# Attention block with shared gated MLP and top-2 routed experts

A Trainium2 kernel in raw Bass, and a series of changes to it. Each change is traced through the code, then its result is given.

The kernel normalises 4096 tokens, makes queries, keys and values, routes each token to two of 12 experts, runs the experts, and then adds attention, a shared gated MLP and the weighted expert rows into `acc`. The expert phase works through 43 tiles of 256 slots. For each tile the sync engine loads the weights into slot `j % 2` of `e1_sb` and `e2_sb`, the scalar and vector engines split the first weights into `e1_hi` and `e1_lo`, and the tensor engine runs `expert_up` for a tile between the `expert_down` steps of the tile before. Every engine has its own instruction stream, and counting semaphores order them; many start with a head start of `RING` = 2, and `e_wlo` with 6, so that the first two users of a two-slot buffer do not wait.

## The inputs

The reference program's inputs, by name, type and shape:

~~~text
L0_attn_x: float32 [8, 512, 128]
L0_attn_W1q: float32 [128, 128]
L0_attn_b1q: float32 [128]
L0_attn_W2q: float32 [128, 128]
L0_attn_b2q: float32 [128]
L0_attn_W1k: float32 [128, 128]
L0_attn_b1k: float32 [128]
L0_attn_W2k: float32 [128, 128]
L0_attn_b2k: float32 [128]
L0_attn_W1v: float32 [128, 128]
L0_attn_b1v: float32 [128]
L0_attn_W2v: float32 [128, 128]
L0_attn_b2v: float32 [128]
L0_attn_ln_w: float32 [128]
L0_attn_ln_b: float32 [128]
L0_ffn_Ws1: float32 [128, 512]
L0_ffn_bs1: float32 [512]
L0_ffn_Ws2: float32 [256, 128]
L0_ffn_bs2: float32 [128]
L0_ffn_We1: float32 [12, 128, 768]
L0_ffn_be1: float32 [12, 768]
L0_ffn_We2: float32 [12, 384, 128]
L0_ffn_be2: float32 [12, 128]
L0_ffn_Wr: float32 [128, 12]
L0_ffn_br: float32 [12]
~~~

## The kernel

This version passes the check below. Parts that the changes do not touch are left out, as marked.

~~~python
import concourse.bass as bass
from concourse import mybir
from contextlib import ExitStack
P = 128
BATCH, SEQ, D = 8, 512, 128
TOKENS = BATCH * SEQ
TPB = SEQ // P
TILES = TOKENS // P
E, TOP = 12, 2
HS, HR = 2 * D, 3 * D
CS, CR = HS // P, HR // P
SLOTS = 256
SUB = SLOTS // P
EXPERT_TILES = (TOP * TOKENS + E * (SLOTS - 1)) // SLOTS
ALL_SLOTS = EXPERT_TILES * SLOTS
SUBTILES = ALL_SLOTS // P
EPS = 1e-5
INV_SCALE = 1.0 / float(128 * 256) ** 0.5
INV_TAU = 1.0 / 1.5
MASKED = -3.0e38
ASSIGN = TOP * TILES
ET = E * TILES
PAIRS = BATCH // 2
E_PAIRS = EXPERT_TILES // 2
CHUNK = 16
INV_STEPS = ASSIGN // CHUNK
RING = 2
C_ID = 0
C_MASK = C_ID + P
C_BEFORE = C_MASK + SEQ
C_REV = C_BEFORE + P
C_TILE = C_REV + ET
C_IOTA = C_TILE + EXPERT_TILES * E
C_TOKEN = C_IOTA + P
C_ALL = C_TOKEN + ASSIGN
B_1 = 0
B_2 = 3
B_S1 = 5
B_ALL = B_S1 + 2 * CS
R_BR = 0
R_B2V = R_BR + E
R_LNW = R_B2V + D
R_LNB = R_LNW + D
R_BS2 = R_LNB + D
R_ALL = R_BS2 + D
W1_ALL = 2 * HR + 2 * CR
W2_ALL = CR * D + D
def block_kernel(nc, x, w1, w2, ws1, ws2, expert1, expert2, wr, consts, bias_cols, bias_rows, out):
    fp32, fp32r, fp16 = mybir.dt.float32, mybir.dt.float32r, mybir.dt.float16
    i32, u32 = mybir.dt.int32, mybir.dt.uint32
    ALU, ACT, AX = mybir.AluOpType, mybir.ActivationFunctionType, mybir.AxisListType
# ... lines 52 to 54 left out
    xn_rows = nc.dram_tensor("xn_rows", [TOKENS, D], fp32, kind="Internal").ap()
    slot_y = nc.dram_tensor("slot_y", [ALL_SLOTS, D], fp32, kind="Internal").ap()
# ... lines 57 to 61 left out
    with ctx:
        def sb(name, shape, dt=fp32):
            return ctx.enter_context(nc.sbuf_tensor(name, shape, dt))
        def sem(name):
            return ctx.enter_context(nc.semaphore(name))
        def sems(*names):
            return [sem(n) for n in names]
# ... lines 69 to 143 left out
        bank = [ctx.enter_context(nc.psum_tensor(f"bank{i}", [P, 512], fp32)) for i in range(8)]
# ... lines 145 to 164 left out
        B_ITEMS, D_ITEMS = 3 * BATCH, CS * BATCH
        SIDE_PAIRS = TILES // 2
        QT = TILES // 4
        HALF = TILES // 2
        block = ctx.enter_context(nc.Block())
        @block.sync
        def _(sp):
# ... lines 172 to 177 left out
            sp.dma_start(brow[:, :], bias_rows).then_inc(bias_in, 16)
            sp.dma_start(bcol[:, :], bias_cols).then_inc(bias_in, 16)
            for n in range(3):
                sp.dma_start(w1_sb[:, n * D:(n + 1) * D], w1[n]).then_inc(w_in, 16)
# ... lines 182 to 192 left out
            def owner_rows(j):
                return ds(sp.value_load(owner[0:1, ds(j, 1)], min_val=0, max_val=E - 1) * P, P)
            def load_first(j, u):
                rows = owner_rows(j)
                sp.wait_ge(e_wlo, CR * (j + 1))
                sp.sem_inc(wait_holder, 1)
                sp.dma_start(e1_sb[:, u, :], expert1_rows[rows, :]).then_inc(e_w1[u], 16)
            def load_second(j, u):
                rows = owner_rows(j)
                sp.wait_ge(e_yev, j + 1)
                sp.sem_inc(wait_holder, 1)
                sp.dma_start(e2_sb[:, u, :], expert2_rows[rows, :]).then_inc(e_w2[u], 16)
            def store(j, u):
                sp.wait_ge(e_yev, j + 1 + RING)
                sp.dma_start(slot_y_tiled[:, ds(j * SUB, SUB), :], ys_sb[:, u, :, :]).then_inc(e_st[u], 16)
            sp.wait_ge(r_owner, 1)
            load_first(0, 0)
            load_first(1, 1)
            sp.wait_ge(a_lo, BATCH + RING)
            load_second(0, 0)
            load_second(1, 1)
            load_first(2, 0)
            with sp.Fori(0, (EXPERT_TILES - 4) // 2) as i:
                for u in range(2):
                    j = 2 * i + 2 + u
                    load_second(j, u)
                    store(j - 2, u)
                    load_first(j + 1, 1 - u)
            for j in range(EXPERT_TILES - 3, EXPERT_TILES):
                load_second(j, j % 2)
                store(j - 2, j % 2)
                if j + 1 < EXPERT_TILES:
                    load_first(j + 1, (j + 1) % 2)
            for j in range(EXPERT_TILES - 2, EXPERT_TILES):
                store(j, j % 2)
            with sp.Fori(0, BATCH) as b:
                sp.wait_ge(f_done, b + 1 + RING)
                sp.dma_start(out_tiled[:, ds(b * TPB, TPB), :], acc[:, ds(b * TPB, TPB), :]).then_inc(stored, 16)
            sp.wait_ge(stored, 16 * BATCH)
        @block.gpsimd
        def _(pool):
            pool.sem_inc(a_lo, RING)
            nc.gpsimd.memset(half_neg[:, :], -0.5).then_inc(set_up, 1)
            nc.gpsimd.memset(ones16[:, :], 1.0).then_inc(set_up, 1)
            nc.gpsimd.memset(zeros16[:, :], 0.0).then_inc(set_up, 1)
            nc.gpsimd.memset(ones_et[:, :], 1.0).then_inc(set_up, 1)
            pool.wait_ge(set_up, 4)
            for h in range(2):
                at = slice(h * HALF, (h + 1) * HALF)
                pool.wait_ge(a_var, h + 1)
                nc.gpsimd.tensor_tensor(x_rstd[:, at], var_eps[:, at], half_neg[:, at], ALU.pow).then_inc(a_rstd, 1)
            with pool.Fori(0, PAIRS) as i:
                for u in range(2):
                    b = 2 * i + u
# ... lines 247 to 252 left out
            def gather_rows(j, u):
                pool.wait_ge(e_tr, j + 1)
                nc.gpsimd.tensor_copy(idx_st[:, u, :], slot_token[:, ds(j * SUB, SUB)]).then_inc(e_idx, 1)
                pool.wait_ge(e_idx, j + 1)
                pool.sem_inc(wait_holder, 1)
                for s in range(SUB):
                    nc.gpsimd.indirect_dma_start(xs_sb[:, u, s, :], None, xn_rows,
                                                 bass.IndirectOffsetOnAxis(ap=idx_st[:, u, s:s + 1], axis=0)).then_inc(e_x[u], 16)
            def prepare(i):
                at = ds(2 * i, 2)
                nc.gpsimd.tensor_tensor(acc[:, at, :], x_all[:, at, :], lnb_bs2[:, :].unsqueeze(1).to_broadcast([P, 2, D]),
                                        ALU.add).then_inc(e_side, 1)
                nc.gpsimd.tensor_tensor(v_all[:, at, :], v_all[:, at, :],
                                        brow[:, R_B2V:R_B2V + D].unsqueeze(1).to_broadcast([P, 2, D]), ALU.add).then_inc(e_side, 1)
            pool.wait_ge(i_map, 1)
            for u in range(2):
# ... lines 269 to 278 left out
            def gather_back(b, u):
                pool.wait_ge(f_done, b + 1)
                nc.gpsimd.tensor_copy(yidx_st[:, u, :, :], slot[:, :, ds(b * TPB, TPB)]).then_inc(f_idx, 1)
                pool.wait_ge(f_idx, b + 1)
                pool.sem_inc(wait_holder, 1)
                for k in range(TOP):
                    for t in range(TPB):
                        nc.gpsimd.indirect_dma_start(y_st[:, u, k, t, :], None, slot_y,
                                                     bass.IndirectOffsetOnAxis(ap=yidx_st[:, u, k, t:t + 1], axis=0)
                                                     ).then_inc(gathered[u], 16)
            pool.wait_ge(e_st[0], 16 * (EXPERT_TILES - E_PAIRS) + 16)
            pool.wait_ge(e_st[1], 16 * E_PAIRS + 16)
            with pool.Fori(0, PAIRS) as i:
# ... lines 292 to 296 left out
        def _(act):
            for s in (a_st, a_hi, b_gelu, b_evac, e_xhi, e_gate, c_on, d_gate):
                act.sem_inc(s, RING)
            for h in range(2):
                act.wait_ge(a_shift, h + 1)
                with act.Fori(h * PAIRS // 2, (h + 1) * PAIRS // 2) as i:
# ... lines 303 to 309 left out
                    for u in range(2):
# ... lines 311 to 313 left out
                        act.wait_ge(a_lo, b + 1)
                        nc.scalar.activation(xnT_st[:, u, :], bank[4 + u][:, :], ACT.Copy).then_inc(a_st, 1)
                        nc.scalar.activation(xT_hi[:, ds(b * SEQ, SEQ)], bank[4 + u][:, :], ACT.Copy).then_inc(a_hi, 1)
            act.wait_ge(w_in, 16 * 8)
            nc.scalar.activation(w1_hi[:, :], w1_sb[:, :], ACT.Copy).then_inc(w_high, 1)
            nc.scalar.activation(ws1_hi[:, :], ws1_sb[:, :], ACT.Copy).then_inc(w_high, 1)
            act.wait_ge(bias_in, 48)
            nc.scalar.mul(qbias[:, :], bcol[:, B_2:B_2 + 1], INV_SCALE).then_inc(w_high, 1)
            act.wait_ge(w_high, 3)
            def gelu(m, n, h):
                act.wait_ge(b_h, m + 1)
                act.wait_ge(b_o, m + 1)
                nc.scalar.activation(h_sb[:, h, :], bank[h][:, :], ACT.Gelu, bias=bcol[:, B_1 + n:B_1 + n + 1]).then_inc(b_gelu, 1)
            def evac(m, b, n, h):
                act.wait_ge(b_o, m + 1 + RING)
                if n == 0:
                    nc.scalar.activation(qT_all[:, ds(b * SEQ, SEQ)], bank[2 + h][:, :], ACT.Identity,
                                         bias=qbias[:, :], scale=INV_SCALE).then_inc(b_evac, 1)
                elif n == 1:
                    nc.scalar.activation(kT_all[:, ds(b * SEQ, SEQ)], bank[2 + h][:, :], ACT.Identity,
                                         bias=bcol[:, B_2 + 1:B_2 + 2]).then_inc(b_evac, 1)
                else:
                    nc.scalar.activation(v_all[:, ds(b * TPB, TPB), :],
                                         bank[2 + h][:, :].rearrange("p (t d) -> p t d", d=D), ACT.Copy).then_inc(b_evac, 1)
            def qkv_pair(i):
                for k in range(6):
                    gelu(6 * i + k, k % 3, k % 2)
                    if k:
                        evac(6 * i + k - 1, 2 * i + (k - 1) // 3, (k - 1) % 3, (k - 1) % 2)
                evac(6 * i + 5, 2 * i + 1, 2, 1)
            qkv_pair(0)
            with act.Fori(1, PAIRS) as i:
                qkv_pair(i)
            act.wait_ge(r_gap, 1)
            nc.scalar.activation(ratio[:, :], gap[:, :], ACT.Exp, scale=INV_TAU).then_inc(r_exp, 1)
            nc.scalar.activation(table_in[:, :], bcol[:, 0:1], ACT.Gelu)
            def weight_high(j, u, pair, c):
                if c == 0:
                    act.wait_ge(e_w1[u], 16 * pair + 16)
                at = slice(c * 2 * P, (c + 1) * 2 * P)
                nc.scalar.activation(e1_hi[:, u, at], e1_sb[:, u, at], ACT.Copy).then_inc(e_whi, 1)
            def rows_high(j, u):
                act.wait_ge(e_tr, j + 1 + RING)
                nc.scalar.activation(xsT_hi[:, u, :], bank[2 + u][:, 0:SLOTS], ACT.Copy).then_inc(e_xhi, 1)
            def expert_gates(j, u, next_pair):
                for c in range(CR):
                    m = CR * j + c
                    g = (CR * u + c) % 2
                    act.wait_ge(e_g, m + 1)
                    act.wait_ge(e_act, m + 1)
                    nc.scalar.activation(egate[:, g, :], bank[4 + g][:, 0:SLOTS], ACT.Gelu,
                                         bias=eb1[:, u, CR + c:CR + c + 1]).then_inc(e_gate, 1)
                    if next_pair is not None:
                        if c == 1:
                            rows_high(j + 1, 1 - u)
                        weight_high(j + 1, 1 - u, next_pair, c)
            for c in range(CR):
                weight_high(0, 0, 0, c)
            rows_high(0, 0)
            expert_gates(0, 0, 0)
            with act.Fori(0, E_PAIRS - 1) as i:
                expert_gates(2 * i + 1, 1, i + 1)
                expert_gates(2 * i + 2, 0, i + 1)
            expert_gates(EXPERT_TILES - 2, 1, E_PAIRS)
            expert_gates(EXPERT_TILES - 1, 0, None)
            def y_scale(b, u):
                act.wait_ge(gathered[u], 16 * TOP * TPB * (b // 2 + 1) if isinstance(b, int) else 16 * TOP * TPB * (turn[0] + 1))
                for k in range(TOP):
                    for t in range(TPB):
                        last = nc.scalar.activation(y_st[:, u, k, t, :], y_st[:, u, k, t, :], ACT.Copy,
                                                    scale=weight[:, k, ds(b * TPB + t, 1)])
                last.then_inc(f_scaled, 1)
            turn = [None]
            act.wait_ge(f_weight, 1)
            act.wait_ge(e_st[0], 16 * (EXPERT_TILES - E_PAIRS) + 16)
            act.wait_ge(e_st[1], 16 * E_PAIRS + 16)
            act.wait_ge(e_side, 2 * SIDE_PAIRS)
            with act.Fori(0, PAIRS) as i:
                turn[0] = i
                for u in range(2):
                    b = 2 * i + u
                    act.wait_ge(c_o, b + 1)
                    nc.scalar.activation(kT_st[:, u, :], kT_all[:, ds(b * SEQ, SEQ)], ACT.Copy).then_inc(c_k, 1)
                for k in range(2 * CS):
                    m = 2 * CS * i + k
# ... lines 399 to 401 left out
                    nc.scalar.activation(gate_sb[:, k % 2, :], bank[4 + k % 2][:, :], ACT.Gelu,
                                         bias=bcol[:, B_S1 + CS + c:B_S1 + CS + c + 1]).then_inc(d_gate, 1)
                    if k == 0:
                        act.wait_ge(c_shift, i + 1)
                        for u in range(2):
                            for t in range(TPB):
                                s = u * TPB + t
                                last = nc.scalar.activation(on_all[:, ds((2 * i + u) * TPB + t, 1), :].rearrange("p a d -> p (a d)"),
                                                            bank[u][:, t * D:(t + 1) * D], ACT.Identity,
                                                            bias=o_shift[:, s:s + 1], scale=o_rstd[:, s:s + 1])
                            last.then_inc(c_on, 1)
                y_scale(2 * i, 0)
                y_scale(2 * i + 1, 1)
        @block.vector
        def _(dve):
            steps = [0]
            def step(ins):
                steps[0] += 1
                ins.then_inc(r_step, 1)
                dve.wait_ge(r_step, steps[0])
            def moments(stats, mean, var, dif, counter, base, made):
                even, odd = stats[:, :, 1], stats[:, :, 4]
                nc.vector.tensor_tensor(mean, even, odd, ALU.add).then_inc(counter, 1)
                nc.vector.tensor_tensor(dif, even, odd, ALU.subtract).then_inc(counter, 1)
                nc.vector.tensor_tensor(var, stats[:, :, 2], stats[:, :, 5], ALU.add).then_inc(counter, 1)
                dve.wait_ge(counter, base + 3)
                nc.vector.tensor_tensor(dif, dif, dif, ALU.mult).then_inc(counter, 1)
                nc.vector.tensor_scalar(var, var, 1.0 / D, EPS, ALU.mult, ALU.add).then_inc(counter, 1)
                nc.vector.tensor_scalar(mean, mean, 0.5, None, ALU.mult).then_inc(counter, 1)
                dve.wait_ge(counter, base + 6)
                nc.vector.scalar_tensor_tensor(var, dif, 0.25, var, ALU.mult, ALU.add).then_inc(made, 1)
            for s in (a_xn, e_act, e_xlo, e_yev, c_mask, d_act, d_acc, f_done):
                dve.sem_inc(s, RING)
            dve.sem_inc(e_wlo, RING * CR)
            for h in range(2):
                for q in (2 * h, 2 * h + 1):
                    dve.wait_ge(x_in[q], 16)
                    with dve.Fori(q * QT // 2, (q + 1) * QT // 2) as t:
                        for s in range(2):
                            last = nc.vector.bn_stats(x_stats[:, ds(2 * t + s, 1), :].rearrange("p a d -> p (a d)"),
                                                      x_all[:, ds(2 * t + s, 1), :].rearrange("p a d -> p (a d)"))
                        last.then_inc(a_stat, 1)
                dve.wait_ge(a_stat, (h + 1) * HALF // 2)
                at = slice(h * HALF, (h + 1) * HALF)
                moments(x_stats[:, at, :], x_mean[:, at], var_eps[:, at], diff[:, at], a_step, 6 * h, a_var)
            for h in range(2):
                at = slice(h * HALF, (h + 1) * HALF)
                dve.wait_ge(a_rstd, h + 1)
                nc.vector.scalar_tensor_tensor(x_shift[:, at], x_mean[:, at], -1.0, x_rstd[:, at], ALU.mult, ALU.mult).then_inc(a_shift, 1)
                with dve.Fori(h * PAIRS // 2, (h + 1) * PAIRS // 2) as i:
                    for u in range(2):
# ... lines 453 to 455 left out
                        for t in range(TPB - 1):
                            last = nc.vector.tensor_scalar(xn_st[:, u, t, :],
                                                           x_all[:, ds(b * TPB + t, 1), :].rearrange("p a d -> p (a d)"),
                                                           x_mean[:, ds(b * TPB + t, 1)], x_rstd[:, ds(b * TPB + t, 1)],
                                                           ALU.subtract, ALU.mult)
                        last.then_inc(a_xn, 1)
            dve.wait_ge(const_in, 16)
            dve.wait_ge(bias_in, 48)
            nc.vector.tensor_copy(before16[:, :], cst[:, C_BEFORE:C_BEFORE + P]).then_inc(cast, 1)
            nc.vector.tensor_copy(iota16[:, :], cst[:, C_IOTA:C_IOTA + P]).then_inc(cast, 1)
            nc.vector.tensor_tensor(lnb_bs2[:, :], brow[:, R_LNB:R_LNB + D], brow[:, R_BS2:R_BS2 + D], ALU.add).then_inc(cast, 1)
            def et(ap):
                return ap.rearrange("p (e t) -> p e t", t=TILES)
            def te(ap):
                return ap.rearrange("p (e t) -> p t e", t=TILES)
            def over_e(ap):
                return ap.unsqueeze(1).to_broadcast([P, E, TILES])
            def over_t(ap):
                return ap.unsqueeze(2).to_broadcast([P, E, TILES])
# ... lines 475 to 478 left out
            for k in range(TOP):
# ... lines 480 to 484 left out
                if k == 0:
                    step(nc.vector.scalar_tensor_tensor(lg2[:, :], choice[:, 0, :], MASKED, lg[:, :], ALU.mult, ALU.add))
                    src = lg2
            nc.vector.tensor_tensor(taken[:, :], choice[:, 0, :], choice[:, 1, :], ALU.add).then_inc(r_taken, 1)
            nc.vector.tensor_tensor(gap[:, :], best[:, 1, :], best[:, 0, :], ALU.subtract).then_inc(r_gap, 1)
            dve.wait_ge(set_up, 4)
# ... lines 491 to 517 left out
            with dve.Fori(0, INV_STEPS // 2) as i:
                for u in range(2):
# ... lines 520 to 527 left out
                    for c in range(CHUNK):
                        last = nc.vector.tensor_scalar(high_token[:, u, c, :], iota16[:, 0:SUBTILES], high_st[:, u, c:c + 1],
                                                       token_st[:, u, c:c + 1], ALU.is_equal, ALU.mult)
                    last.then_inc(i_high, 1)
            step(nc.vector.tensor_tensor(ended[:, :].rearrange("p (j e) -> p j e", e=E),
                                         tile_end[:, :].unsqueeze(1).to_broadcast([P, EXPERT_TILES, E]),
                                         tile_no.rearrange("p (j e) -> p j e", e=E), ALU.is_le))
            step(nc.vector.tensor_reduce(owner_f[:, :], ended[:, :].rearrange("p (j e) -> p j e", e=E), AX.X, ALU.add))
            nc.vector.tensor_scalar(owner[:, :], owner_f[:, :], float(E - 1), None, ALU.min).then_inc(r_owner, 1)
            dve.wait_ge(i_done, 1)
            nc.vector.tensor_scalar(slot_token[:, :], bank[4][:, 0:SUBTILES], float(TOKENS // 2), None, ALU.add).then_inc(i_map, 1)
            dve.wait_ge(r_exp, 1)
            step(nc.vector.tensor_scalar(denom[:, :], ratio[:, :], 1.0, None, ALU.add))
            step(nc.vector.reciprocal(weight[:, 0, :], denom[:, :]))
            nc.vector.tensor_tensor(weight[:, 1, :], ratio[:, :], weight[:, 0, :], ALU.mult).then_inc(f_weight, 1)
            def weight_low(j, u, pair, c):
                if c == 0:
                    dve.wait_ge(e_w1[u], 16 * pair + 16)
                    nc.vector.tensor_copy(eb1[:, u, :], e1_sb[:, u, 2 * HR:W1_ALL])
                dve.wait_ge(e_whi, CR * j + c + 1)
                at = slice(c * 2 * P, (c + 1) * 2 * P)
                nc.vector.tensor_tensor(e1_lo[:, u, at], e1_sb[:, u, at], e1_hi[:, u, at].bitcast(fp32),
                                        ALU.subtract).then_inc(e_wlo, 1)
            def rows_low(j, u):
                dve.wait_ge(e_xhi, j + 1 + RING)
                nc.vector.tensor_tensor(xsT_lo[:, u, :], bank[2 + u][:, 0:SLOTS], xsT_hi[:, u, :].bitcast(fp32),
                                        ALU.subtract).then_inc(e_xlo, 1)
            def expert_act(j, u, next_pair):
                for c in range(CR):
                    m = CR * j + c
                    g = (CR * u + c) % 2
                    dve.wait_ge(e_a, m + 1)
                    dve.wait_ge(e_gate, m + 1 + RING)
                    nc.vector.scalar_tensor_tensor(eact[:, u, c, :], bank[6 + g][:, 0:SLOTS], eb1[:, u, c:c + 1],
                                                   egate[:, g, :], ALU.add, ALU.mult).then_inc(e_act, 1)
                    if next_pair is not None:
                        if c == 1:
                            rows_low(j + 1, 1 - u)
                        if c == 0:
                            dve.wait_ge(e_act, CR * j + RING)
                        weight_low(j + 1, 1 - u, next_pair, c)
            def expert_rows(j, u, pair):
                dve.wait_ge(e_y, j + 1 + RING)
                dve.wait_ge(e_st[u], 16 * pair + 16)
                for s in range(SUB):
                    last = nc.vector.tensor_tensor(ys_sb[:, u, s, :], bank[u][:, s * D:(s + 1) * D], eb2[:, u, :], ALU.add)
                last.then_inc(e_yev, 1)
            for c in range(CR):
                weight_low(0, 0, 0, c)
            rows_low(0, 0)
            expert_act(0, 0, 0)
            with dve.Fori(0, E_PAIRS - 1) as i:
                expert_act(2 * i + 1, 1, i + 1)
                expert_rows(2 * i, 0, i)
                expert_act(2 * i + 2, 0, i + 1)
                expert_rows(2 * i + 1, 1, i)
            expert_act(EXPERT_TILES - 2, 1, E_PAIRS)
            expert_rows(EXPERT_TILES - 3, 0, E_PAIRS - 1)
            expert_act(EXPERT_TILES - 1, 0, None)
            expert_rows(EXPERT_TILES - 2, 1, E_PAIRS - 1)
            expert_rows(EXPERT_TILES - 1, 0, E_PAIRS)
            def scores_out(i, k):
                u, j = k // TPB, k % TPB
                w = SEQ - j * P
                dve.wait_ge(c_s, 2 * TPB * i + k + 1)
                nc.vector.tensor_tensor(sT[:, u, j, 0:w], bank[2 + k % 2][:, 0:w], mask[:, 0:w], ALU.mult).then_inc(c_mask, 1)
            def row_stats(b, u):
                dve.wait_ge(c_o, b + 1 + RING)
                for t in range(TPB):
                    last = nc.vector.bn_stats(o_stats[:, u * TPB + t, :], bank[u][:, t * D:(t + 1) * D])
                last.then_inc(c_stat, 1)
            def shared_act(i, k):
                m = 2 * CS * i + k
                c = k % CS
                dve.wait_ge(d_a, m + 1)
                dve.wait_ge(d_gate, m + 1 + RING)
                if c == 0:
                    dve.wait_ge(d_y, 2 * i + k // CS + 1)
                nc.vector.scalar_tensor_tensor(act_sb[:, k // CS, c, :], bank[6 + k % 2][:, :], bcol[:, B_S1 + c:B_S1 + c + 1],
                                               gate_sb[:, k % 2, :], ALU.add, ALU.mult).then_inc(d_act, 1)
            def add_attention(b):
                at = ds(b * TPB, TPB)
                dve.wait_ge(c_on, b + 1 + RING)
                nc.vector.tensor_tensor(on_all[:, at, :], on_all[:, at, :],
                                        brow[:, R_LNW:R_LNW + D].unsqueeze(1).to_broadcast([P, TPB, D]), ALU.mult).then_inc(f_w, 1)
                dve.wait_ge(f_w, b + 1)
                nc.vector.tensor_tensor(acc[:, at, :], acc[:, at, :], on_all[:, at, :], ALU.add).then_inc(f_res, 1)
            def add_shared(b, u):
                at = ds(b * TPB, TPB)
                dve.wait_ge(d_y, b + 1 + RING)
                dve.wait_ge(f_res, b + 1)
                nc.vector.tensor_tensor(acc[:, at, :], acc[:, at, :], bank[2 + u][:, :].rearrange("p (t d) -> p t d", d=D),
                                        ALU.add).then_inc(d_acc, 1)
            def add_experts(b, u):
                at = ds(b * TPB, TPB)
                dve.wait_ge(f_scaled, b + 1)
                dve.wait_ge(d_acc, b + 1 + RING)
                nc.vector.tensor_tensor(acc[:, at, :], acc[:, at, :], y_st[:, u, 0, :, :], ALU.add).then_inc(f_y0, 1)
                dve.wait_ge(f_y0, b + 1)
                nc.vector.tensor_tensor(acc[:, at, :], acc[:, at, :], y_st[:, u, 1, :, :], ALU.add).then_inc(f_done, 1)
            dve.wait_ge(e_side, 2 * SIDE_PAIRS)
            with dve.Fori(0, PAIRS) as i:
# ... lines 630 to 651 left out
        def _(pe):
# ... lines 653 to 655 left out
            def split_mm(dst, w_high, w_low, x_high, x_low):
                mm(dst, w_high, x_high, start=True, stop=False)
                mm(dst, w_high, x_low, start=False, stop=False)
                return mm(dst, w_low, x_high, start=False, stop=True)
            pe.wait_ge(const_in, 16)
            pe.wait_ge(bias_in, 48)
            with pe.Fori(0, PAIRS) as i:
                for u in range(2):
# ... lines 664 to 667 left out
                    for t in range(TPB):
                        last = nc.tensor.transpose(bank[4 + u][:, t * P:(t + 1) * P], xn_st[:, u, t, :], ident)
                    last.then_inc(a_tr, 1)
                for u in range(2):
                    b = 2 * i + u
                    pe.wait_ge(a_st, b + 1 + RING)
                    for t in range(TPB):
                        last = mm(bank[6][:, ds((b * TPB + t) * E, E)], xnT_st[:, u, t * P:(t + 1) * P], wr_sb[:, :],
                                  start=True, stop=True)
                    last.then_inc(a_lg, 1)
            def hidden(m, b, n, h):
                pe.wait_ge(b_gelu, m + 1)
                split_mm(bank[h][:, :], w1_hi[:, n * D:(n + 1) * D], w1_lo[:, n * D:(n + 1) * D],
                         xT_hi[:, ds(b * SEQ, SEQ)], xT_lo[:, ds(b * SEQ, SEQ)]).then_inc(b_h, 1)
            def second(m, n, h):
                pe.wait_ge(b_gelu, m + 1 + RING)
                pe.wait_ge(b_evac, m + 1)
                if n < 2:
                    mm(bank[2 + h][:, :], w2_sb[:, n, :], h_sb[:, h, :], start=True, stop=True).then_inc(b_o, 1)
                else:
                    for t in range(TPB):
                        last = mm(bank[2 + h][:, t * D:(t + 1) * D], h_sb[:, h, t * P:(t + 1) * P], w2_sb[:, n, :],
                                  start=True, stop=True)
                    last.then_inc(b_o, 1)
            def qkv_pair(i):
                for k in range(6):
                    hidden(6 * i + k, 2 * i + k // 3, k % 3, k % 2)
                    if k:
                        second(6 * i + k - 1, (k - 1) % 3, (k - 1) % 2)
                second(6 * i + 5, 2, 1)
            pe.wait_ge(w_low, 2)
            pe.wait_ge(a_lo, BATCH + RING)
            qkv_pair(0)
            pe.wait_ge(r_taken, 1)
            pe.wait_ge(cast, 2)
            pe.wait_ge(set_up, 4)
            mm(bank[6][:, 0:ET], before16[:, :], taken[:, :], start=True, stop=True).then_inc(r_rank, 1)
            mm(bank[7][:, 0:ET], ones16[:, :], taken[:, :], start=True, stop=True).then_inc(r_rank, 1)
            with pe.Fori(1, PAIRS) as i:
                qkv_pair(i)
            mm(bank[4][:, 0:SUBTILES], zeros16[:, :], zeros16[:, 0:SUBTILES], start=True, stop=False)
            with pe.Fori(0, INV_STEPS // 2) as i:
                for u in range(2):
                    pe.wait_ge(i_high, 2 * i + u + 1)
                    for c in range(CHUNK):
                        last = mm(bank[4][:, 0:SUBTILES], low_hot[:, u, c, :], high_token[:, u, c, :], start=False, stop=False)
                    last.then_inc(i_mm, 1)
            mm(bank[4][:, 0:SUBTILES], zeros16[:, :], zeros16[:, 0:SUBTILES], start=False, stop=True).then_inc(i_done, 1)
            def slot_transposes(j, u, pair):
                pe.wait_ge(e_x[u], 16 * SUB * pair + 16 * SUB)
                pe.wait_ge(e_xlo, j + 1)
                for s in range(SUB):
                    last = nc.tensor.transpose(bank[2 + u][:, s * P:(s + 1) * P], xs_sb[:, u, s, :], ident)
                last.then_inc(e_tr, 1)
            def expert_up(j, u, c):
                m = CR * j + c
                g = (CR * u + c) % 2
                if c == 0:
                    pe.wait_ge(e_xlo, j + 1 + RING)
                pe.wait_ge(e_wlo, m + 1 + RING * CR)
                pe.wait_ge(e_gate, m + 1)
                at = slice((2 * c + 1) * P, (2 * c + 2) * P)
                split_mm(bank[4 + g][:, 0:SLOTS], e1_hi[:, u, at], e1_lo[:, u, at], xsT_hi[:, u, :], xsT_lo[:, u, :]).then_inc(e_g, 1)
                pe.wait_ge(e_act, m + 1)
                at = slice(2 * c * P, (2 * c + 1) * P)
                split_mm(bank[6 + g][:, 0:SLOTS], e1_hi[:, u, at], e1_lo[:, u, at], xsT_hi[:, u, :], xsT_lo[:, u, :]).then_inc(e_a, 1)
            def expert_down(j, u, pair, c):
                if c == 0:
                    pe.wait_ge(e_w2[u], 16 * pair + 16)
                    pe.wait_ge(e_yev, j + 1)
                pe.wait_ge(e_act, CR * j + c + 1 + RING)
                for s in range(SUB):
                    last = mm(bank[u][:, s * D:(s + 1) * D], eact[:, u, c, s * P:(s + 1) * P], e2_sb[:, u, c * D:(c + 1) * D],
                              start=(c == 0 and s == 0), stop=(c == CR - 1 and s == SUB - 1))
                if c == CR - 1:
                    last.then_inc(e_y, 1)
            def expert(j, u, before_pair, next_pair):
                for c in range(CR):
                    expert_up(j, u, c)
                    if c == 1 and next_pair is not None:
                        slot_transposes(j + 1, 1 - u, next_pair)
                    if before_pair is not None:
                        expert_down(j - 1, 1 - u, before_pair, c)
            pe.wait_ge(b_evac, B_ITEMS + RING)
            pe.wait_ge(i_map, 1)
            slot_transposes(0, 0, 0)
            expert(0, 0, None, 0)
            with pe.Fori(0, E_PAIRS - 1) as i:
                expert(2 * i + 1, 1, i, i + 1)
                expert(2 * i + 2, 0, i, i + 1)
            expert(EXPERT_TILES - 2, 1, E_PAIRS - 1, E_PAIRS)
            expert(EXPERT_TILES - 1, 0, E_PAIRS - 1, None)
            for c in range(CR):
                expert_down(EXPERT_TILES - 1, 0, E_PAIRS, c)
            def scores(i, k):
                u, j = k // TPB, k % TPB
                b = 2 * i + u
                if j == 0:
                    pe.wait_ge(c_k, b + 1)
                pe.wait_ge(c_mask, 2 * TPB * i + k + 1)
                mm(bank[2 + k % 2][:, 0:SEQ - j * P], kT_st[:, u, j * P:(j + 1) * P],
                   qT_all[:, ds(b * SEQ + j * P, SEQ - j * P)], start=True, stop=True).then_inc(c_s, 1)
            def attend(i, u):
                b = 2 * i + u
                pe.wait_ge(c_mask, 2 * TPB * i + TPB * (u + 1) + RING)
                pe.wait_ge(c_on, b + 1)
                for t in range(TPB):
                    for j in range(t + 1):
                        last = mm(bank[u][:, t * D:(t + 1) * D], sT[:, u, j, (t - j) * P:(t - j + 1) * P],
                                  v_all[:, ds(b * TPB + j, 1), :].rearrange("p a d -> p (a d)"), start=(j == 0), stop=(j == t))
                last.then_inc(c_o, 1)
            def shared_up(i, k):
                m = 2 * CS * i + k
                c = k % CS
                at = ds((2 * i + k // CS) * SEQ, SEQ)
                pe.wait_ge(d_gate, m + 1)
                cols = slice(HS + c * P, HS + (c + 1) * P)
                split_mm(bank[4 + k % 2][:, :], ws1_hi[:, cols], ws1_lo[:, cols], xT_hi[:, at], xT_lo[:, at]).then_inc(d_g, 1)
                pe.wait_ge(d_act, m + 1)
                cols = slice(c * P, (c + 1) * P)
                split_mm(bank[6 + k % 2][:, :], ws1_hi[:, cols], ws1_lo[:, cols], xT_hi[:, at], xT_lo[:, at]).then_inc(d_a, 1)
            def shared_down(i, u):
                pe.wait_ge(d_act, 2 * CS * i + CS * (u + 1) + RING)
                pe.wait_ge(c_mask, 2 * TPB * (i + 1) + RING)
                for t in range(TPB):
                    for c in range(CS):
                        last = mm(bank[2 + u][:, t * D:(t + 1) * D], act_sb[:, u, c, t * P:(t + 1) * P], ws2_sb[:, c, :],
                                  start=(c == 0), stop=(c == CS - 1))
                last.then_inc(d_y, 1)
            pe.wait_ge(e_yev, EXPERT_TILES + RING)
            pe.wait_ge(e_side, 2 * SIDE_PAIRS)
            with pe.Fori(0, PAIRS) as i:
# ... lines 800 to 812 left out
def kernel(**inputs):
# ... lines 814 to 816 left out
    def a(name):
        return np.ascontiguousarray(inputs["L0_" + name])
# ... lines 819 to 827 left out
    c[:, C_TOKEN:C_ALL] = np.tile(np.arange(TILES), TOP)[None, :] * P + row - TOKENS // 2
# ... lines 829 to 842 left out
    args = [nc.dram_tensor(f"in_{n}", v.shape, mybir.dt.from_np(v.dtype), kind="ExternalInput").ap() for n, v in arrays.items()]
    out = nc.dram_tensor("out_0", (BATCH, SEQ, D), mybir.dt.float32, kind="ExternalOutput").ap()
# ... lines 845 to 848 left out
~~~

## The check

Each version is built for the chip and then run in the instruction-level simulator with its race detector on. The run must end, and the outputs must be finite and agree with the reference within bounds. A version can fail by a data race (a PSUM bank conflict among them), a semaphore race, a deadlock, NaN or inf, wrong values, a read of memory that it has not written, or a refusal by the build. The simulator fills memory that was never written with NaN and refuses most reads of bytes that still belong to an earlier tile.

## Change 1, to the kernel above

~~~diff
--- before.py
+++ after.py
@@ -346,11 +346,12 @@
                 qkv_pair(i)
             act.wait_ge(r_gap, 1)
             nc.scalar.activation(ratio[:, :], gap[:, :], ACT.Exp, scale=INV_TAU).then_inc(r_exp, 1)
-            nc.scalar.activation(table_in[:, :], bcol[:, 0:1], ACT.Gelu)
+            THIRD = 2 * HR // CR
             def weight_high(j, u, pair, c):
                 if c == 0:
                     act.wait_ge(e_w1[u], 16 * pair + 16)
-                at = slice(c * 2 * P, (c + 1) * 2 * P)
+                    act.wait_ge(e_y, j + 1)
+                at = slice(c * THIRD, (c + 1) * THIRD)
                 nc.scalar.activation(e1_hi[:, u, at], e1_sb[:, u, at], ACT.Copy).then_inc(e_whi, 1)
             def rows_high(j, u):
                 act.wait_ge(e_tr, j + 1 + RING)
~~~

The change drops the Gelu activation into `table_in`, names the slice width of `weight_high` `THIRD`, and adds a wait on `e_y` before a tile's first slice. Two things are to be checked: whether the tensor engine can bring `e_y` to `j + 1` while the scalar engine is held in `weight_high`, and whether the slices written to `e1_hi` match those `weight_low` reads at each `e_whi` count.

`expert_down` adds 1 to `e_y` per tile, 43 in all, and `expert_rows(EXPERT_TILES - 1, 0, E_PAIRS)` waits for 45, so `e_y` has a head start of 2. That meets the waits of tiles 0 and 1. For a later tile `j + 1` the scalar engine, having issued gate `c` = 0 of tile `j`, waits for `j + 2`, which needs `expert_down` through tile `j - 1`. Its last step stands behind `expert_up(j, u, 2)`, which waits for `e_gate` and `e_act` at 3j + 3. With head starts of 2, that is gate and product `c` = 0 of tile `j`. The gate is already issued, and the vector engine makes the product before it enters `weight_low(j + 1, ...)`. The other waits ahead of that step, `e_yev` at `j` and `e_xlo` at `j + 2` among them, need nothing of the scalar engine beyond what it has issued. The scalar engine is therefore always released.

`THIRD` is 768 // 3 = 256, equal to `2 * P`, so slice `c` covers the columns that `weight_low` reads once `e_whi` is `CR * j + c + 1`, one increment per slice. The dropped Gelu carries no `.then_inc`. The Trainium skill's page "ScalarE: Activation LUTs" says that a table load is placed before every activation that needs one, so later Gelus keep their table.

Verdict: it passes the check.

Result: the version passed the check.

## Change 2, to the kernel above

This one passes the check and is taken as given; a later change starts from it.

~~~diff
--- before.py
+++ after.py
@@ -354,7 +354,7 @@
                 nc.scalar.activation(e1_hi[:, u, at], e1_sb[:, u, at], ACT.Copy).then_inc(e_whi, 1)
             def rows_high(j, u):
                 act.wait_ge(e_tr, j + 1 + RING)
-                nc.scalar.activation(xsT_hi[:, u, :], bank[2 + u][:, 0:SLOTS], ACT.Copy).then_inc(e_xhi, 1)
+                nc.scalar.activation(xsT_hi[:, u, :], bank[4 + u][:, SLOTS:2 * SLOTS], ACT.Copy).then_inc(e_xhi, 1)
             def expert_gates(j, u, next_pair):
                 for c in range(CR):
                     m = CR * j + c
~~~

## Change 3, to the kernel above

~~~diff
--- before.py
+++ after.py
@@ -212,12 +212,13 @@
             load_second(0, 0)
             load_second(1, 1)
             load_first(2, 0)
+            load_first(3, 1)
             with sp.Fori(0, (EXPERT_TILES - 4) // 2) as i:
                 for u in range(2):
                     j = 2 * i + 2 + u
                     load_second(j, u)
                     store(j - 2, u)
-                    load_first(j + 1, 1 - u)
+                    load_first(j + 2, u)
             for j in range(EXPERT_TILES - 3, EXPERT_TILES):
                 load_second(j, j % 2)
                 store(j - 2, j % 2)
~~~

The change issues `load_first(3, 1)` before the loop on the sync engine and makes each turn of the loop load tile `j + 2` into slot `u`. Two things are to be checked: whether the wait on `e_wlo` in `load_first` covers every read of the tile that leaves `e1_sb[:, u, :]`, and whether the prologue, loop and unchanged tail together load each tile exactly once.

In the loop `load_first(j + 2, u)` waits for `e_wlo` at 3(j + 3), which is the head start of 6 plus three slices for each of tiles 0 to `j`. Each `weight_low` slice of tile `j` follows `e_whi` at `CR * j + c + 1`, so the scalar engine has read that slice too, and the copy into `eb1` stands ahead on the vector queue. The wait covers every read of the leaving tile.

The prologue loads tiles 0 to 3. The loop makes 19 trips, `j` runs from 2 to 39, and tiles 4 to 41 are loaded. The tail at `j` = 40 still calls `load_first(j + 1, (j + 1) % 2)`, so tile 41 goes into slot 1 a second time. That call waits for `e_wlo` at 126, met by tile 39, and `store(38, 0)` ahead of it waits only for `expert_rows` of tile 38. The vector engine next runs `expert_act` of tile 40, whose `weight_low` reads tile 41 once `e_w1[1]` is 336, which the 21 loads up to the loop's end give. Nothing orders that read against the repeated write, a race. Both copies carry the same bytes, so the fault is the missing order and not the values.

Verdict: it fails with a data race.

Result: the version failed with a data race.

~~~text
RaceCondition: Single-core race (core 0)
WRITE(scratch) without proper synchronization with prior op READ(scratch) which is DVE instruction #600, but this WRITE is only synchronized with DVE instructions through #597. The current op is SDMA packets on HWDGE queue of SP (qSPDynamicHW) engines 0,1,2,3,4,5,6,7,8,9,10,11,12,13,14,15 (#146 on engine 0).
Prior Instruction I-2082 : DVE TensorTensor wait:S[e_whi]>=R[DVE_tmp_2079] out=[dt.float32r@e1_lo_set+768:[[1536, 128], [1, 256]]] in=[dt.float32@scratch_set+774:[[3456, 128], [1, 256]], dt.float32@e1_hi_set+768:[[1536, 128], [1, 256]]] op=AluOpType.subtract  update:S[e_wlo]++1
[cut]
~~~

## Change 4, on top of change 2

~~~diff
--- before.py
+++ after.py
@@ -550,7 +550,7 @@
                                         ALU.subtract).then_inc(e_wlo, 1)
             def rows_low(j, u):
                 dve.wait_ge(e_xhi, j + 1 + RING)
-                nc.vector.tensor_tensor(xsT_lo[:, u, :], bank[2 + u][:, 0:SLOTS], xsT_hi[:, u, :].bitcast(fp32),
+                nc.vector.tensor_tensor(xsT_lo[:, u, :], bank[4 + u][:, SLOTS:2 * SLOTS], xsT_hi[:, u, :].bitcast(fp32),
                                         ALU.subtract).then_inc(e_xlo, 1)
             def expert_act(j, u, next_pair):
                 for c in range(CR):
@@ -563,14 +563,12 @@
                     if next_pair is not None:
                         if c == 1:
                             rows_low(j + 1, 1 - u)
-                        if c == 0:
-                            dve.wait_ge(e_act, CR * j + RING)
                         weight_low(j + 1, 1 - u, next_pair, c)
             def expert_rows(j, u, pair):
                 dve.wait_ge(e_y, j + 1 + RING)
                 dve.wait_ge(e_st[u], 16 * pair + 16)
                 for s in range(SUB):
-                    last = nc.vector.tensor_tensor(ys_sb[:, u, s, :], bank[u][:, s * D:(s + 1) * D], eb2[:, u, :], ALU.add)
+                    last = nc.vector.tensor_tensor(ys_sb[:, u, s, :], bank[2 * u + s][:, 0:D], eb2[:, u, :], ALU.add)
                 last.then_inc(e_yev, 1)
             for c in range(CR):
                 weight_low(0, 0, 0, c)
@@ -717,7 +715,7 @@
                 pe.wait_ge(e_x[u], 16 * SUB * pair + 16 * SUB)
                 pe.wait_ge(e_xlo, j + 1)
                 for s in range(SUB):
-                    last = nc.tensor.transpose(bank[2 + u][:, s * P:(s + 1) * P], xs_sb[:, u, s, :], ident)
+                    last = nc.tensor.transpose(bank[4 + u][:, SLOTS + s * P:SLOTS + (s + 1) * P], xs_sb[:, u, s, :], ident)
                 last.then_inc(e_tr, 1)
             def expert_up(j, u, c):
                 m = CR * j + c
@@ -737,8 +735,8 @@
                     pe.wait_ge(e_yev, j + 1)
                 pe.wait_ge(e_act, CR * j + c + 1 + RING)
                 for s in range(SUB):
-                    last = mm(bank[u][:, s * D:(s + 1) * D], eact[:, u, c, s * P:(s + 1) * P], e2_sb[:, u, c * D:(c + 1) * D],
-                              start=(c == 0 and s == 0), stop=(c == CR - 1 and s == SUB - 1))
+                    last = mm(bank[2 * u + s][:, 0:D], eact[:, u, c, s * P:(s + 1) * P], e2_sb[:, u, c * D:(c + 1) * D],
+                              start=(c == 0), stop=(c == CR - 1))
                 if c == CR - 1:
                     last.then_inc(e_y, 1)
             def expert(j, u, before_pair, next_pair):
~~~

The change moves the transposed rows to the upper half of `bank[4 + u]`, gives each `expert_down` group its own bank, and removes a wait on `e_act` from `expert_act`. Two things are to be checked: whether transposes and gate sums can share `bank[4 + u]` without disturbing each other's data or reads, and whether `weight_low` rewrites `eb1[:, u, :]` only after the previous reads of that slot.

In `expert_up` the gate sums of chunk `c` go to `bank[4 + g]` with `g = (CR * u + c) % 2`. For tile 0, `c` = 1 gives bank 5, columns 0 to 255, and raises `e_g` to 2. Right after that chunk, `slot_transposes(1, 1, 0)` now writes bank 5, columns 256 to 511. It waits for `e_x[1]` and for `e_xlo` at 2, and neither depends on the scalar engine's Gelu of chunk 1. That Gelu waits for `e_g` at 2 and `e_act` at 2, both met before the transposes. The bytes differ and the gate group is closed, but the Trainium skill's PSUM page says that two engines on one bank and quadrant collide even at disjoint columns. The transposes and the Gelu read are unordered on bank 5.

The removed wait held tile 2's copy into `eb1[:, 0, :]` until all three products of tile 0 were counted. The wait left, `e_gate` at 6, follows a gate that waited for `e_act` at 4, which covers products 0 and 1 but not the third. Whether or not that lost wait matters within the one vector queue, it arises in `expert_act` of tile 1, after the bank conflict in tile 0.

Verdict: it fails with a data race.

Result: the version failed with a data race.

~~~text
PsumBankConflict: PSUM bank conflict (core 0): Activation READ(bank5) and the earlier PE WRITE(bank5) both use PSUM bank 5, partitions 0-31, and nothing orders them: the earlier instruction is PE instruction #268 and engine Activation is only synchronized with PE instructions through #263. Two engines may not access one 2048-byte PSUM bank within the same 32-partition quadrant at the same time, reads included and whether or not their bytes overlap (here partitions 0-127 on PE and 0-127 on Activation): the bank is one single-ported RAM per partition and the hardware does not arbitrate. On trn2 the NEFF runs to completion and NRT reports TRAINIUM_NC_ERROR_TYPE_PSUM_COLLISION (NRT_EXEC_COMPLETED_WITH_ERR, code 1004), a colliding read can return corrupted data and a colliding Activation or DVE write is mostly dropped; measured for every pairing of a PE write, an Activation read or write and a DVE read or write in one block, clean across quadrants and across banks. Order the two with a semaphore wait, or put them on different banks. (neuron-cc's scheduler fences such pairs, in a pass concourse does not run; Tile serializes the accesses to each PSUM bank.)
[cut]
~~~
